# A change to a kernel

A Trainium2 kernel in raw Bass. Each change is traced through the code before it is run; then its result is given, and at the end why.

## The inputs

From the reference program:

~~~python
kernel_name = 'mk_gps_d2_gnn_r32_a1d1ba'
~~~

The reference program's inputs, by name, type and shape:

~~~text
x: float32 [3125, 256]
src: int32 [50000]
dst: int32 [50000]
edge_attr_3: float32 [50000, 3]
L0_gnn_W: float32 [256, 256]
L0_gnn_a_src: float32 [8, 32]
L0_gnn_a_dst: float32 [8, 32]
L0_gnn_edge_W: float32 [256, 3]
L0_gnn_edge_b: float32 [256]
L0_gnn_bias: float32 [256]
L0_mix_wq: float32 [256, 256]
L0_mix_wk: float32 [256, 256]
L0_mix_wv: float32 [256, 256]
L0_mix_wo: float32 [256, 256]
L0_mix_bo: float32 [256]
L0_mix_ln_k_g: float32 [64]
L0_mix_ln_k_b: float32 [64]
L0_mix_ln_v_g: float32 [64]
L0_mix_ln_v_b: float32 [64]
L0_ffn_gate_w: float32 [256, 8]
L0_ffn_gate_b: float32 [8]
L0_ffn_w1: float32 [8, 256, 1024]
L0_ffn_b1: float32 [8, 1024]
L0_ffn_w2: float32 [8, 1024, 256]
L0_ffn_b2: float32 [8, 256]
L1_gnn_W1: float32 [256, 512]
L1_gnn_att_src1: float32 [4, 128]
L1_gnn_att_dst1: float32 [4, 128]
L1_gnn_b1: float32 [512]
L1_gnn_W2: float32 [512, 256]
L1_gnn_att_src2: float32 [1, 256]
L1_gnn_att_dst2: float32 [1, 256]
L1_gnn_b2: float32 [256]
L1_mix_W_qkv: float32 [256, 384]
L1_mix_W_out: float32 [128, 256]
L1_mix_b_out: float32 [256]
L1_ffn_router_w: float32 [32, 256]
L1_ffn_router_b: float32 [32]
L1_ffn_W1: float32 [32, 256, 64]
L1_ffn_b1: float32 [32, 64]
L1_ffn_W2: float32 [32, 64, 256]
L1_ffn_b2: float32 [32, 256]
~~~

## The kernel

This version passes the check below. Parts that the changes do not touch are left out, as marked.

~~~python
from contextlib import ExitStack
import concourse.bass as bass
from concourse import mybir
F32 = mybir.dt.float32
BF16 = mybir.dt.bfloat16
I32 = mybir.dt.int32
FP8 = mybir.dt.float8e4
ALU = mybir.AluOpType
ACT = mybir.ActivationFunctionType
AX = mybir.AxisListType.X
P = 128
N = 3125
D = 256
E = 50000
NT = -(-N // P)
NLAST = N - (NT - 1) * P
NPAD = NT * P
U = 5
EB = 256
NB = -(-E // EB)
W = NB + NT - 1
SUB = EB // P
WS = W * SUB
WC = 2
WP = W // WC
# ... lines 26 to 28 left out
H0, DH0 = 8, 32
MH, MD = 4, 64
# ... lines 31 to 39 left out
ROW0 = H0 * (DH0 + 1)
# ... lines 41 to 48 left out
    def sbuf(self, name, shape, dt=F32):
        return self.stack.enter_context(self.nc.sbuf_tensor(name, shape, dt))
# ... lines 51 to 58 left out
    def sem(self, name):
        s = self.nc.alloc_semaphore(f"{self.name}_{name}")
        self.sems.append(s)
        return s
    def sem_sw(self, name):
        return self.nc.alloc_semaphore(f"{self.name}_{name}")
    def sbuf(self, name, shape, dt=F32):
        return self.stack.enter_context(self.nc.sbuf_tensor(f"{self.name}_{name}", shape, dt))
# ... lines 67 to 81 left out
def split3(step, out, value, rest):
    dve = step.engine
    step(dve.tensor_copy(out[0], value))
    step(dve.tensor_tensor(rest[0], value, out[0], ALU.subtract))
    step(dve.tensor_copy(out[1], rest[0]))
    step(dve.tensor_tensor(rest[1], rest[0], out[1], ALU.subtract))
    step(dve.tensor_copy(out[2], rest[1]))
def aligned(engine, first, last):
    return engine.bass.Fori(first, last, engines=[engine.engine], head_slot={engine.engine: 0})
class Steps:
    def __init__(self, engine, sem):
        self.engine, self.sem, self.n = engine, sem, 0
# ... lines 94 to 97 left out
def edge_items(prog, K, x, dst):
    with Stage(prog, "items") as st:
# ... lines 100 to 123 left out
        attr_parts = K.arena_b[0:WP, 3072:3072 + WC * 10 * EB // 2].bitcast(BF16).rearrange("p (c k e) -> p c k e", c=WC, k=10)
# ... lines 125 to 152 left out
        s_rows = st.sem("rows")
# ... lines 154 to 157 left out
        s_turn = st.sem("turn")
# ... lines 159 to 166 left out
        def _(sp):
# ... lines 168 to 184 left out
            planes = K.edge_rows.rearrange("g (m a e) -> (g m) a e", m=2, a=2)
# ... lines 186 to 200 left out
        def _(pool):
# ... lines 202 to 214 left out
            for c in range(WC):
                at = [bass.IndirectOffsetOnAxis(ap=b_col[:, c, a:a + 1], axis=0) for a in range(3)]
                pool.indirect_dma_start(gdst[:, c, :], None, K.dst_s, at[0]).then_inc(s_gather, 16)
                pool.indirect_dma_start(gsrc[:, c, :], None, K.src_s, at[0]).then_inc(s_gather, 16)
                for a in range(3):
                    pool.indirect_dma_start(gattr[:, c, a, :], None, K.attr_s, at[a]).then_inc(s_gather, 16)
            pool.wait_ge(s_gather, 16 * 5 * WC)
        @block.vector
        def _(dve):
# ... lines 224 to 237 left out
            dve.sem_inc(s_count, 1)
# ... lines 239 to 298 left out
def layer_norm(prog, K, name):
    with Stage(prog, name) as st:
# ... lines 301 to 307 left out
        s_xn, s_turn, s_free = st.sem("xn"), st.sem("turn"), st.sem("free")
# ... lines 309 to 337 left out
        def _(act):
            act.wait_ge(s_mom, 7)
            act.activation(std[:, :], var[:, :], ACT.Sqrt, bias=K.eps[:, 0:1]).then_inc(s_std, 1)
            with act.Fori(0, NT // U) as i:
                for j in range(U):
                    t = i * U + j
                    act.wait_ge(s_turn, t + 1)
                    act.activation(K.xn_t[:, :, bass.ds(t * P, P)], ps[:, j, 0:2, :], ACT.Copy).then_inc(s_free, 1)
# ... lines 346 to 353 left out
def order_edges(prog, K, A):
    SLOTS = NB * EB
    L = SLOTS // P
    dst = A["dst"].rearrange("b e -> (b e)")
    with Stage(prog, "order") as st:
        here = K.xn[:, 0:2, :].rearrange("p t d -> p (t d)")[:, 0:L].bitcast(I32)
        after = K.xn[:, 2:4, :].rearrange("p t d -> p (t d)")[:, 0:L].bitcast(I32)
# ... lines 361 to 367 left out
        attr = st.sbuf("attr", [P, 3])
        bits = st.sbuf("bits", [P, 1], I32)
        digit = st.sbuf("digit", [P, 1])
        hot = st.sbuf("hot", [P, P])
# ... lines 372 to 378 left out
        planes = K.arena_a[:, 5 * L:10 * L].rearrange("p (a j) -> p a j", a=5)
# ... lines 380 to 383 left out
        s_read, s_sent, s_load, s_store = (st.sem_sw(n) for n in ("read", "sent", "load", "store"))
        s_hot, s_mm, s_used, s_rank, s_step, s_split = (st.sem(n) for n in ("hot", "mm", "used", "rank", "step", "split"))
        block = st.block()
        @block.sync
        def _(sp):
# ... lines 389 to 394 left out
            sp.dma_start(K.attr_s, A["attr"]).then_inc(s_copy, 16)
            sp.wait_ge(s_copy, 48)
        @block.gpsimd
        def _(pool):
# ... lines 399 to 405 left out
            with pool.If(unsorted > 0):
                pool.wait_ge(s_copy, 48)
                for turn, (pi, ai, po, ao) in enumerate(((A["pair"], A["attr_rows"], K.pair_a, K.attr_a),
                                                         (K.pair_a, K.attr_a, K.pair_b, K.attr_b))):
                    with pool.Fori(0, L) as b:
                        pool.wait_ge(s_used, 2 * L * turn + b + 1)
                        pool.nop(nofuse=True)
                        pool.dma_start(pair[:, :], pi[bass.ds(b * P, P), :]).then_inc(s_read, 16)
                    with pool.Fori(0, L) as b:
                        pool.wait_ge(s_used, 2 * L * turn + L + b + 1)
                        pool.nop(nofuse=True)
                        pool.dma_start(pair[:, :], pi[bass.ds(b * P, P), :]).then_inc(s_read, 16)
                        pool.dma_start(attr[:, :], ai[bass.ds(b * P, P), :]).then_inc(s_load, 16)
                        pool.wait_ge(s_rank, L * turn + b + 1)
                        pool.wait_ge(s_load, 16 * (L * turn + b + 1))
                        pool.nop(nofuse=True)
                        at = bass.IndirectOffsetOnAxis(ap=rank[:, 0:1], axis=0)
                        pool.indirect_dma_start(po, at, pair[:, :], None).then_inc(s_sent, 16)
                        pool.indirect_dma_start(ao, at, attr[:, :], None).then_inc(s_sent, 16)
                        pool.wait_ge(s_sent, 32 * (L * turn + b + 1))
                        pool.nop(nofuse=True).then_inc(s_step, 1)
                pool.dma_start(pairs, K.pair_b.rearrange("(p j) a -> p j a", p=P)).then_inc(s_load, 16)
                pool.dma_start(attrs, K.attr_b.rearrange("(p j) a -> p j a", p=P)).then_inc(s_load, 16)
                pool.wait_ge(s_split, 5)
                for a, out in enumerate((K.src_s, K.dst_s)):
                    pool.dma_start(out.rearrange("b e -> (b e)").rearrange("(p j) -> p j", p=P), planes[:, a, :].bitcast(I32)).then_inc(s_store, 16)
                for a in range(3):
                    pool.dma_start(K.attr_s[a * NB:(a + 1) * NB, :].rearrange("b e -> (b e)").rearrange("(p j) -> p j", p=P),
                                   planes[:, 2 + a, :]).then_inc(s_store, 16)
# ... lines 435 to 437 left out
        def _(pe):
# ... lines 439 to 443 left out
            with pe.If(unsorted > 0):
                with pe.Fori(0, 4 * L) as b:
                    pe.wait_ge(s_hot, b + 1)
                    pe.matmul(ps_b[:, :], lhsT=tri[:, :], rhs=hot[:, :], start=True, stop=True)
                    pe.matmul(ps_n[:, :], lhsT=ones[:, :], rhs=hot[:, :], start=True, stop=True).then_inc(s_mm, 1)
            pe.nop(nofuse=True)
        @block.vector
        def _(dve):
# ... lines 452 to 459 left out
            with dve.If(unsorted > 0):
                def one_hot(turn, b, n):
# ... lines 462 to 469 left out
                    dve.tensor_scalar(hot[:, :], digit_id[:, :], digit[:, 0:1], None, ALU.is_equal).then_inc(s_hot, 1)
                    dve.wait_ge(s_mm, n + 1)
                dve.sem_inc(s_used, 1)
                for turn in range(2):
                    dve.memset(count[:, :], 0.0)
                    dve.drain()
                    with dve.Fori(0, L) as b:
# ... lines 477 to 480 left out
                        dve.nop(nofuse=True).then_inc(s_used, 1)
# ... lines 482 to 485 left out
                    with dve.Fori(0, L) as b:
# ... lines 487 to 490 left out
                        dve.tensor_tensor(spread[:, :], spread[:, :], hot[:, :], ALU.mult)
# ... lines 492 to 497 left out
                        dve.nop(nofuse=True).then_inc(s_used, 1)
                dve.wait_ge(s_load, 16 * (2 * L + 2))
                for a in range(2):
                    dve.tensor_copy(planes[:, a, :].bitcast(I32), pairs[:, :, a]).then_inc(s_split, 1)
                for a in range(3):
                    dve.tensor_copy(planes[:, 2 + a, :], attrs[:, :, a]).then_inc(s_split, 1)
                dve.wait_ge(s_split, 5)
            dve.nop(nofuse=True)
def load_rows(sp, sem, dst, rows):
    return sp.dma_start(dst, rows.partition_broadcast(P).rearrange("p a d -> p (a d)")).then_inc(sem, 16)
def project_l0(prog, K, A):
    R = DH0 + 1
    with Stage(prog, "proj0") as st:
# ... lines 511 to 520 left out
        groups = U * 2 * MH
        gsum = st.sbuf("gsum", [P, groups])
        gmean = st.sbuf("gmean", [P, groups])
        gsq = st.sbuf("gsq", [P, groups])
        gstd = st.sbuf("gstd", [P, groups])
        grstd = st.sbuf("grstd", [P, groups])
# ... lines 527 to 540 left out
        def _(sp):
# ... lines 542 to 553 left out
            with sp.Fori(0, NT) as t:
                sp.wait_ge(s_hout, t + 1)
                sp.dma_start(K.table0[bass.ds(t * P, P), 0:ROW0], K.tab0[:, t, :]).then_inc(s_table, 16)
            sp.wait_ge(s_adout, NT)
            sp.dma_start(K.table0[:, ROW0:ROW0 + H0].rearrange("(t p) h -> p t h", p=P), K.att_n[:, :, 0:H0]).then_inc(s_table, 16)
            sp.wait_ge(s_table, 16 * (NT + 1))
        @block.gpsimd
        def _(pool):
            st.clear_stale(pool)
            pool.memset(K.tab0[:, :, :].rearrange("p t (h r) -> p (t h) r", r=R)[:, :, DH0:R], 1.0).then_inc(s_ones, 1)
# ... lines 564 to 609 left out
        def _(act):
            def tile_out(t):
                act.wait_ge(s_h, t + 1)
                act.activation(K.tab0[:, t, :].rearrange("p (h r) -> p h r", r=R)[:, :, 0:DH0],
                               ps_h[:, t % 2, 0:D].rearrange("p (h d) -> p h d", d=DH0), ACT.Copy).then_inc(s_hout, 1)
                act.activation(K.att_n[:, t, :], ps_h[:, t % 2, D:D + 2 * H0], ACT.Copy).then_inc(s_adout, 1)
                act.wait_ge(s_kv, t + 1)
                act.activation(kv[:, t, :], ps_kv[:, t % 2, :], ACT.Copy).then_inc(s_kvout, 1)
# ... lines 618 to 627 left out
        def _(dve):
# ... lines 629 to 634 left out
            for a, tmp in ((0, att_w), (1, att_w2)):
                step(dve.tensor_tensor(tmp[:, :, :], w[:, :, 0:D], att[:, a, :].unsqueeze(1).broadcast_to([P, 2, D]), ALU.mult))
                dve.tensor_reduce(w[:, :, D + a * H0:D + (a + 1) * H0], tmp[:, :, :].rearrange("p k (h d) -> p k h d", h=H0),
                                  AX, ALU.add).then_inc(s_wa, 1)
            for c in range(NT // U):
                part = kv[:, c * U:(c + 1) * U, :].rearrange("p t (g d) -> p (t g) d", d=MD)
                dve.wait_ge(s_kvout, (c + 1) * U)
                step(dve.tensor_reduce(gsum[:, :], part, AX, ALU.add))
                step(dve.tensor_scalar(gmean[:, :], gsum[:, :], 1.0 / MD, None, ALU.mult))
                dve.tensor_tensor(part, part, gmean[:, :].unsqueeze(2).broadcast_to([P, groups, MD]), ALU.subtract).then_inc(s_cen, 1)
                dve.wait_ge(s_sq, c + 1)
                dve.tensor_reduce(gsq[:, :], square[:, :, :].rearrange("p t (g d) -> p (t g) d", d=MD), AX, ALU.add).then_inc(s_var, 1)
                dve.wait_ge(s_std, c + 1)
                step(dve.reciprocal(grstd[:, :], gstd[:, :]))
                dve.tensor_tensor(part, part, grstd[:, :].unsqueeze(2).broadcast_to([P, groups, MD]), ALU.mult).then_inc(s_norm, 1)
            step(dve.memset(kv_t[:, :, :], 0.0))
            dve.wait_ge(s_c, 1)
            for h in range(2):
                ins = dve.tensor_scalar(kv_t[h * MD:(h + 1) * MD, :, h * MD:(h + 1) * MD],
                                        ps_c[h * MD:(h + 1) * MD, :, h * MD:(h + 1) * MD], 1.0 / N, None, ALU.mult)
            ins.then_inc(s_bd, 1)
            dve.wait_ge(s_kvo, 1)
            dve.tensor_copy(kvo[:, :, :], ps_m[:, :, 0:D]).then_inc(s_kvos, 1)
            dve.wait_ge(s_m, 1)
            dve.tensor_copy(K.mix[:, :, :], ps_c[:, :, 0:D]).then_inc(s_kvos, 1)
            dve.wait_ge(s_kvos, 2)
# ... lines 661 to 675 stand in the diff
        enc_w = st.sbuf("enc_w", [R, D])
        enc_rest = st.sbuf("enc_rest", [R, 2, D])
# ... lines 678 to 755 stand in the diff
                        for s in range(SUB):
                            for c in range(3):
                                ins = pe.matmul(ps_hd[:, m, s, 0:D + H], lhsT=hot[:, q, edges[s]],
                                                rhs=near[:, window, c, :], start=(c == 0), stop=(c == 2))
# ... lines 760 to 801 stand in the diff
                g = i * Q + q
                dve.wait_ge(s_load[q], 32 * (i + 1))
                dve.wait_ge(s_hd, G * g + G)
                dve.tensor_scalar(hot[:, q, :], rel[:, q, :], K.iota_part[:, 0:1], None, ALU.is_equal).then_inc(s_hot, 1)
# ... lines 806 to 820 stand in the diff
                    if q + 2 < Q:
                        one_hot(i, q + 2)
                    elif not tail:
# ... lines 824 to 831 stand in the diff
            for c in range(2):
                for u in range(NT // U):
# ... lines 834 to 840 stand in the diff
            step(dve.tensor_scalar(part_is[:, 2:3], K.iota_part[0:R, :], float(2 * R // 3), None, ALU.is_ge))
            step(dve.tensor_tensor(part_is[:, 1:2], part_is[:, 0:1], part_is[:, 2:3], ALU.add))
            step(dve.tensor_scalar(part_is[:, 1:2], part_is[:, 1:2], -1.0, 1.0, ALU.mult, ALU.add))
            step(dve.tensor_scalar(enc_rows[:, :], enc_parts[:, 0, :], part_is[:, 0:1], None, ALU.mult))
# ... lines 845 to 856 stand in the diff
            turned = flat[:, 0:WS * H].rearrange("p (j c h) -> p j c h", c=C, h=H)
            view = al.rearrange("p (c j) h -> p j c h", c=C)
            for c in range(C):
# ... lines 860 to 867 stand in the diff
        q = n % Q
        if n >= Q:
            pool.wait_ge(s_free[q], 16 * (n // Q))
        for s in range(SUB):
            pool.indirect_dma_start(rows[:, q, s, :], None, table,
                                    bass.IndirectOffsetOnAxis(ap=K.src_col[:, w * SUB + s:w * SUB + s + 1], axis=0)).then_inc(K.gath[q], 16)
def store_rows(queue, K, kept, first, rows, count, s_free):
    Q = rows.shape[1]
    for n in range(count):
        q = n % Q
        queue.wait_ge(K.gath[q], K.gathered[q] + 16 * SUB * (n // Q + 1))
        queue.dma_start(kept[(first + n) * EB:(first + n + 1) * EB, :].rearrange("(s p) r -> p s r", p=P),
                        rows[:, q, :, :]).then_inc(s_free[q], 16)
    for q in range(Q):
        queue.wait_ge(s_free[q], 16 * len(range(q, count, Q)))
def count_gathered(K, n, Q):
    for q in range(Q):
        K.gathered[q] += 16 * SUB * len(range(q, n, Q))
def edge_scores_l1(prog, K, name, H, C, RW, table, kept):
    with Stage(prog, name) as st:
        G, Q, QL = 2, 5, 10
        GS = G * SUB
        T3 = NT + 3
        al = K.al[:, 0:WS * H].rearrange("p (s h) -> p s h", h=H)
        flat = K.xn[:, :, :].rearrange("p t d -> p (t d)")
        hot_bits = st.sbuf("hot", [P, QL, G * EB], BF16)
        hot = hot_bits[:, :, :].bitcast(FP8).rearrange("p q (m a e) -> p q m a e", m=G, a=2)
        spare = K.arena_a[:, K.arena_a.shape[1] - WS * T3 // 2:] if H == 1 else K.arena_b[:, 0:WS * T3 // 2]
        pick = spare.bitcast(BF16).rearrange("p (k n) -> p k n", n=T3)
        at = WS * H1
        prod = flat[:, at:at + Q * GS * H * T3].rearrange("p (q k n) -> p q k n", q=Q, k=GS)
        at += Q * GS * H1 * T3
        near = flat[:, at:at + W * H * 3 // 2].bitcast(BF16).rearrange("p (w h c) -> p w h c", h=H, c=3)
        src_terms = st.sbuf("src_terms", [P, 3, H, NT], BF16)
        dst_t = st.sbuf("dst_t", [NT, H, P])
        is_window = st.sbuf("is_window", [NT, W])
        rest = st.sbuf("rest", [P, 2, H, NT])
        near_rest = K.arena_a[:, 0:2 * H * W].rearrange("p (r h w) -> p r h w", r=2, h=H)
        held = K.arena_a[:, 2 * H * W:2 * H * W + KQ * SUB * RW].rearrange("p (q s r) -> p q s r", q=KQ, s=SUB)
# ... lines 907 to 909 left out
        s_load = [st.sem(f"load{q}") for q in range(QL)]
        s_pick = [st.sem(f"pick{c}") for c in range(2)]
        s_free = [st.sem(f"free{q}") for q in range(KQ)]
        s_terms, s_turn, s_near, s_mm, s_prod, s_red, s_fin = (
            st.sem(n) for n in ("terms", "turn", "near", "mm", "prod", "red", "fin"))
        turns = W // (G * QL)
# ... lines 916 to 918 left out
        def _(sp):
            with aligned(sp, 0, turns) as i:
                for q in range(QL):
                    g = i * QL + q
                    sp.wait_ge(s_mm, g + 1)
                    sp.dma_start(hot_bits[:, q, :], K.hots[bass.ds(g * P, P), :]).then_inc(s_load[q], 16)
        @block.scalar
        def _(act):
            first = QL * GS
            act.dma_start(pick[:, 0:first, :].rearrange("p k n -> p (k n)"), K.picks[:, 0:first * T3]).then_inc(s_pick[0], 16)
            act.dma_start(pick[:, first:, :].rearrange("p k n -> p (k n)"), K.picks[:, first * T3:]).then_inc(s_pick[1], 16)
            store_rows(act, K, kept, 0, held, early, s_free)
# ... lines 931 to 935 left out
        def _(pe):
            pe.sem_inc(s_mm, QL)
            for h in range(H):
                ins = pe.transpose(ps_t[0:NT, h * P:(h + 1) * P], K.att_n[:, :, H + h], K.ident[:, :])
            ins.then_inc(s_turn, 1)
            pe.wait_ge(s_terms, 2)
            for h in range(H):
                ins = pe.matmul(ps_n[:, h // 2, (h % 2) * W:(h % 2 + 1) * W], lhsT=dst_t[:, h, :], rhs=is_window[:, :], start=True, stop=True)
            ins.then_inc(s_near, 1)
            pe.wait_ge(s_terms, 12)
            for g in range(W // G):
                    q = g % QL
                    pe.wait_ge(s_load[q], 16 * (g // QL + 1))
                    pe.wait_ge(s_prod, g + 1)
                    for m in range(G):
                        for s in range(SUB):
                            k = m * SUB + s
                            at_k = ps[:, q % Q, k * H * T3:(k + 1) * H * T3].rearrange("p (h t) -> p h t", t=T3)
                            for c in range(3):
                                pe.matmul(at_k[:, :, 0:NT], lhsT=hot[:, q, m, 1, s * P:(s + 1) * P],
                                          rhs=src_terms[:, c, :, :], start=(c == 0), stop=(c == 2))
                            ins = pe.matmul(at_k[:, :, NT:T3], lhsT=hot[:, q, m, 0, s * P:(s + 1) * P],
                                            rhs=near[:, g * G + m, :, :], start=True, stop=True)
                    ins.then_inc(s_mm, 1)
        @block.vector
        def _(dve):
            def mask(i, q):
                g = i * QL + q
                dve.wait_ge(s_mm, g + 1 + QL)
                dve.wait_ge(s_red, g + 1)
                dve.tensor_tensor(prod[:, q % Q, :, :].rearrange("p k (h t) -> p k h t", t=T3), ps[:, q % Q, 0:GS * H * T3].rearrange("p (k h t) -> p k h t", k=GS, t=T3),
                                  pick[:, bass.ds(g * GS, GS), :].unsqueeze(2).broadcast_to([P, GS, H, T3]), ALU.mult).then_inc(s_prod, 1)
            def total(i, q):
                g = i * QL + q
                dve.wait_ge(s_prod, g + 1 + Q)
                dve.tensor_reduce(al[:, bass.ds(g * GS, GS), :].rearrange("p k h -> p (k h)") if H == 1 else al[:, bass.ds(g * GS, GS), :],
                                  prod[:, q % Q, :, :].rearrange("p k (h t) -> p (k h) t", t=T3) if H == 1 else prod[:, q % Q, :, :].rearrange("p k (h t) -> p k h t", t=T3),
                                  AX, ALU.add).then_inc(s_red, 1)
            def turn(i, head=False):
                for q in range(QL):
                    mask(i, q)
                    if q:
                        total(i, q - 1)
                    elif not head:
                        total(i - 1, QL - 1)
            step = Steps(dve, s_terms)
# ... lines 982 to 984 left out
            split3(step, [src_terms[:, c, :, :] for c in range(3)], K.att_n[:, :, 0:H].rearrange("p t h -> p h t"), [rest[:, r, :, :] for r in range(2)])
            dve.wait_ge(s_near, 1)
            if H == 1:
                split3(step, [near[:, :, 0, c] for c in range(3)], ps_n[:, 0, 0:W], [near_rest[:, r, 0, :] for r in range(2)])
            else:
                split3(step, [near[:, :, :, c].rearrange("p w (b a) -> p b a w", a=2) for c in range(3)],
                       ps_n[:, :, 0:2 * W].rearrange("p b (a w) -> p b a w", a=2),
                       [near_rest[:, r, :, :].rearrange("p (b a) w -> p b a w", a=2) for r in range(2)])
            for s in (s_prod, s_red):
                dve.sem_inc(s, Q)
# ... lines 995 to 997 left out
            with aligned(dve, 0, turns - 1) as i:
                turn(i + 1)
            total(turns - 1, QL - 1)
            dve.wait_ge(s_red, W // G + Q)
            turned = flat[:, 0:WS * H].rearrange("p (j c h) -> p j c h", c=C, h=H)
            view = al.rearrange("p (c j) h -> p j c h", c=C)
            for c in range(C):
                ins = dve.scalar_tensor_tensor(turned[:, :, c, :], view[:, :, c, :], NEG_SLOPE, view[:, :, c, :], ALU.mult, ALU.max)
            ins.then_inc(s_fin, 1)
            dve.wait_ge(s_fin, 1)
        count_gathered(K, early, KQ)
def segment_softmax(prog, K, name, H, C, keep_max=None, RW=0, table=None, kept=None):
    J = WS // C
    R, L = C * H, J * P
    G = min(4, 512 // P)
    with Stage(prog, name) as st:
        al = K.al[:, 0:WS * H].rearrange("p (s h) -> p s h", h=H)
        turn = K.xn[:, :, :].rearrange("p t d -> p (t d)")[:, 0:WS * H]
# ... lines 1016 to 1018 left out
        run = st.sbuf("run", [R, L]) if H == 1 else K.arena_b[0:R, 0:L]
# ... lines 1020 to 1028 left out
        turns = J // G
# ... lines 1030 to 1035 left out
        def _(sp):
            for pen, rows in ((pen_p, K.pen_prev), (pen_n, K.pen_next)):
                sp.dma_start(pen,
                             bass.AP(tensor=rows.tensor, offset=0, ap=[[L, C], [0, H], [1, L]])).then_inc(s_pen, 16)
            if late:
                store_rows(sp, K, kept, early, held, late, s_free)
# ... lines 1042 to 1082 left out
        def _(act):
            for g in range(turns):
                act.wait_ge(s_turn, g + 1)
                act.activation(score[:, g * G * P:(g + 1) * G * P], ps_in[0:R, g % 2, 0:G * P], ACT.Copy).then_inc(s_score, 1)
            act.wait_ge(s_diff, 1)
            act.activation(score[:, :], score[:, :], ACT.Exp).then_inc(s_exp, 1)
            def put(out, b):
                act.activation(out, ps_in[:, b % 2, 0:G * R].rearrange("p (j c h) -> p c j h", j=G, h=H), ACT.Copy).then_inc(s_out, 1)
# ... lines 1091 to 1093 left out
            if keep_max is not None:
                kept = keep_max.rearrange("p (c j) h -> p c j h", j=J)
# ... lines 1096 to 1098 left out
                act.activation(keep_max[:, :, H], K.last_col[:, :], ACT.Copy).then_inc(s_out, 1)
# ... lines 1100 to 1135 left out
def aggregate(prog, K, name, H, RW, table, kept, acc, extra):
# ... lines 1137 to 1139 left out
    with Stage(prog, name) as st:
        U2, QH, J = 4, 5, J1
# ... lines 1142 to 1144 left out
        al = K.al[:, 0:WS * H].rearrange("p (s h) -> p s h", h=H)
        xn = K.xn[:, :, :].rearrange("p t d -> p (t d)")
# ... lines 1147 to 1150 left out
        hot = st.sbuf("hot", [P, QH, SUB, P])
        ps = st.psum("ps", [P, U2, B, 512])
        s_gath, gathered = K.gath, list(K.gathered)
# ... lines 1154 to 1156 left out
        rows, landed = {}, {}
# ... lines 1158 to 1166 left out
        def _(sp):
            for n, w in enumerate(STAGED):
                if n >= QS:
                    sp.wait_ge(s_sum, STAGED[n - QS] + 1)
                sp.dma_start(rows[w][:, :, 0:RW], kept[n * EB:(n + 1) * EB, :].rearrange("(s p) r -> p s r", p=P)).then_inc(s_rows[n % QS], 16)
        @block.gpsimd
        def _(pool):
# ... lines 1174 to 1177 left out
            for n, w in enumerate(direct):
                if n >= QD:
                    pool.wait_ge(s_sum, direct[n - QD] + 1)
                for s in range(SUB):
                    pool.indirect_dma_start(rows[w][:, s, 0:RW], None, table,
                                            bass.IndirectOffsetOnAxis(ap=K.src_col[:, w * SUB + s:w * SUB + s + 1], axis=0)).then_inc(s_gath[n % QD], 16)
        @block.scalar
        def _(act):
            for w in range(W):
                act.wait_ge(*landed[w][0:2])
                act.activation(rows[w][:, :, RW:RW + X], extra[:, w * SUB:(w + 1) * SUB, :], ACT.Copy).then_inc(s_act, 1)
# ... lines 1189 to 1194 left out
        def _(pe):
            if B * part > RW + X:
                pe.wait_ge(s_pad, QD + QS)
            for w in range(W):
# ... lines 1199 to 1201 left out
                if w >= U2:
                    pe.wait_ge(s_acc, w - U2 + 2)
# ... lines 1204 to 1209 left out
        def _(dve):
            def message(i, j):
                w = i * J + j
                dve.tensor_tensor(hot[:, j % QH, :, :], K.iota_row[:, :].unsqueeze(1).broadcast_to([P, SUB, P]),
                                  K.rel_col[:, bass.ds(w * SUB, SUB)].unsqueeze(2).broadcast_to([P, SUB, P]), ALU.is_equal).then_inc(s_ready, 1)
# ... lines 1215 to 1219 left out
            def add(i, j):
# ... lines 1221 to 1225 left out
                dve.tensor_tensor(out, out, ps[:, j % U2, :, 0:part], ALU.add).then_inc(s_acc, 1)
# ... lines 1227 to 1238 left out
            dve.wait_ge(s_acc, W + 1)
        for q in range(QD):
            K.gathered[q] += 16 * SUB * (len(direct) // QD)
def aggregate_l0(prog, K):
    H, acc, blank = H0, K.acc0, K.slots1
    R = DH0 + 1
    with Stage(prog, "sum0") as st:
        Q, U2 = 5, 4
        J = Q * U2
        AHEAD = 2
        al = K.al[:, 0:WS * H].rearrange("p (s h) -> p s h", h=H)
        rows = st.sbuf("rows", [P, Q, SUB, ROW0])
        hot = st.sbuf("hot", [P, Q, SUB, P])
        away = st.sbuf("away", [P, 2, SUB, P])
        one = st.sbuf("one", [P, 1])
# ... lines 1254 to 1258 left out
        s_one, s_away, s_hot, s_msg0, s_msg1, s_sum, s_acc = (st.sem(n) for n in ("one", "away", "hot", "msg0", "msg1", "sum", "acc"))
        turns = W // J
        block = st.block()
        @block.sync
        def _(sp):
            with aligned(sp, 0, turns) as i:
                for j in range(J):
                    w, q = i * J + j, j % Q
                    sp.wait_ge(s_sum, w + 1)
                    sp.dma_start(rows[:, q, :, :], K.edge_h0[bass.ds(w * EB, EB), :].rearrange("(s p) r -> p s r", p=P)).then_inc(s_rows[q], 16)
        @block.scalar
        def _(act):
# ... lines 1271 to 1273 left out
            def distance(i, j):
                w = i * J + j
                act.wait_ge(s_hot, w + 1)
# ... lines 1277 to 1279 left out
            def one_hot(i, j):
# ... lines 1281 to 1283 left out
                act.activation(hot[:, q, :, :], away[:, j % 2, :, :], ACT.Relu, bias=one[:, 0:1], scale=-1.0).then_inc(s_hot, 1)
            act.sem_inc(s_hot, 2)
            act.wait_ge(s_one, 1)
# ... lines 1287 to 1308 left out
        def _(pe):
            pe.sem_inc(s_sum, Q)
# ... lines 1311 to 1351 left out
    R = DH0 + 1
# ... lines 1353 to 1410 left out
def route_l0(prog, K, A):
    FAR = 1.0e6
    with Stage(prog, "route0") as st:
# ... lines 1414 to 1419 left out
        logits, tmp, hot, before, placed = (st.sbuf(n, [P, NT, E0]) for n in ("logits", "tmp", "hot", "before", "placed"))
        total, upto = st.sbuf("total", [P, NT, E0]), st.sbuf("upto", [P, NT, E0])
        best, pick, esum, prob, place, kept, slot, far, away = (
# ... lines 1423 to 1425 left out
        s_w, s_const, s_logits, s_dve, s_hot, s_count = (st.sem(n) for n in ("w", "const", "logits", "dve", "hot", "count"))
# ... lines 1427 to 1452 left out
        def _(pe):
# ... lines 1454 to 1460 left out
            flat = hot[:, :, :].rearrange("p t e -> p (t e)")
# ... lines 1462 to 1503 left out
def experts_l0(prog, K, A):
# ... lines 1505 to 1507 left out
    with Stage(prog, "moe0") as st:
# ... lines 1509 to 1511 left out
        rows = [a[:, at + e * M * D:at + (e + 1) * M * D].rearrange("p (m d) -> p m d", m=M) for e in range(2)]
# ... lines 1513 to 1520 left out
        T3, QR, LAG = NT + 3, 8, 3
# ... lines 1522 to 1525 left out
        hot = hot_bits.bitcast(FP8)
        groups = W // 2
# ... lines 1528 to 1530 left out
        s_pick, s_picks, s_hot = st.sem("pick"), st.sem_sw("picks"), st.sem("hot")
# ... lines 1532 to 1537 left out
        def _(sp):
            sp.dma_start(b1[:, :], A["f0_b1"]).then_inc(s_b, 16)
            load_rows(sp, s_b, b2[:, :, :].rearrange("p e d -> p (e d)"), A["f0_b2"])
            def load(e, j):
                sp.dma_start(rows[j][:, 0:M - 1, :], K.slots[bass.ds(e * CAP, (M - 1) * P), :].rearrange("(m p) d -> p m d", p=P)).then_inc(s_in[j], 16)
                sp.dma_start(rows[j][0:size[-1], M - 1, :], K.slots[bass.ds(e * CAP + (M - 1) * P, size[-1]), :]).then_inc(s_in[j], 16)
# ... lines 1544 to 1665 left out
def project_l1(prog, K, A):
    R = DH1 + 1
    with Stage(prog, "proj1") as st:
# ... lines 1669 to 1675 left out
        s_w, s_wa, s_dve, s_one, s_h, s_a, s_row, s_att = (st.sem(n) for n in ("w", "wa", "dve", "one", "h", "a", "row", "att"))
# ... lines 1677 to 1729 left out
def linear_attention_l1(prog, K, A):
    KD = LH * LD
    with Stage(prog, "mix1") as st:
# ... lines 1733 to 1739 left out
        G = -(-N // 512)
# ... lines 1741 to 1855 left out
def middle_l1(prog, K, A):
    R = DH1 + 1
    HW = H1 * DH1
    with Stage(prog, "mid1") as st:
# ... lines 1860 to 1876 left out
        s_one, s_weights = st.sem("one"), st.sem("weights")
# ... lines 1878 to 2034 left out
def route_l1(prog, K, A):
    with Stage(prog, "route1") as st:
        shape = [P, NT, E1]
        WIDE = NT * E1
# ... lines 2039 to 2044 left out
        logits, tmp, hot, total = (K.al[:, k * WIDE:(k + 1) * WIDE].rearrange("p (t e) -> p t e", e=E1) for k in range(4))
        upto, before, placed = (K.arena_b[:, k * WIDE:(k + 1) * WIDE].rearrange("p (t e) -> p t e", e=E1) for k in range(3))
# ... lines 2047 to 2050 left out
        which = st.sbuf("which", [P, T1])
        ps_l = st.psum("ps_l", [P, 2, 512])
        ps_c = st.psum("ps_c", [P, 2, 2, 512])
        s_w, s_const, s_logits, s_dve, s_hot, s_count, s_slot = (st.sem(n) for n in ("w", "const", "logits", "dve", "hot", "count", "slot"))
# ... lines 2055 to 2075 left out
        def _(pe):
# ... lines 2077 to 2083 left out
            flat = hot.rearrange("p t e -> p (t e)")
# ... lines 2085 to 2123 left out
def experts_l1(prog, K, A):
    with Stage(prog, "moe1") as st:
        Q, U2 = 4, 2
# ... lines 2127 to 2131 left out
        rows, w, xs_t, h_t, y = tile.values()
# ... lines 2133 to 2137 left out
        s_b, s_one, s_t, s_xt, s_h, s_ht, s_y, s_yb = (st.sem(n) for n in ("b", "one", "t", "xt", "h", "ht", "y", "yb"))
        turns = T1 // Q
# ... lines 2140 to 2170 left out
            def turn(i, head=False, tail=False):
                for q in range(Q):
                    if q + 1 < Q:
                        turn_rows(i, q + 1)
                    elif not tail:
                        turn_rows(i + 1, 0)
                    up(i, q)
                    if q:
                        down(i, q - 1)
                    elif not head:
                        down(i - 1, Q - 1)
# ... lines 2182 to 2191 left out
        def _(act):
            def load(i, q):
                j = i * Q + q
                act.wait_ge(s_y, j + 1)
                act.dma_start(rows[:, q, :], K.slots1[bass.ds(j * P, P), :]).then_inc(s_in[q], 16)
# ... lines 2197 to 2200 left out
            def turn(i, tail=False):
                for q in range(Q):
                    j = i * Q + q
                    if q + 2 < Q:
                        load(i, q + 2)
                    elif not tail:
                        load(i + 1, q + 2 - Q)
                    expert = act.value_load(K.expert_at[0:1, bass.ds(j, 1)], min_val=0, max_val=E1 - 1)
                    act.wait_ge(s_h, j + 1 + Q)
                    act.wait_ge(s_y, j + 1)
                    act.activation(h_t[0:F1, q, :], ps_h[0:F1, q % U2, 0:P], ACT.Relu, bias=b1[:, bass.ds(expert, 1)]).then_inc(s_ht, 1)
# ... lines 2212 to 2227 left out
            def turn(i, tail=False):
                for q in range(Q):
                    if q + 1 < Q:
                        turned(i, q + 1)
                    elif not tail:
                        turned(i + 1, 0)
                    if isinstance(i, int) and i * Q + q == 0:
                        continue
                    back = (i, q - 1) if q else (i - 1, Q - 1)
                    result(*back, stored=not (isinstance(i, int) and back[0] == 0))
# ... lines 2238 to 2283 left out
def stages(prog, K, A, out):
# ... lines 2285 to 2299 left out
    for H, C, RW, table, kept, acc in ((H1, C1, H1 * (DH1 + 1), K.table1, K.kept1, K.acc1),
                                       (1, C2, D + 1, K.table2, K.kept2, K.acc2)):
        keep = K.al[:, WS * H:WS * (2 * H + 1)].rearrange("p (s h) -> p s h", h=H + 1)
# ... lines 2303 to 2314 left out
def build(nc, A, out):
    with ExitStack() as stack:
        prog = Program(nc, stack)
        K = Keep()
        K.x = prog.sbuf("x", [P, NT, D])
        K.xn = prog.sbuf("xn", [P, NT, D])
        K.xn_t = prog.sbuf("xn_t", [P, 2, NPAD])
        K.ident = prog.sbuf("ident", [P, P])
        K.iota_row = prog.sbuf("iota_row", [P, P])
        K.iota_part = prog.sbuf("iota_part", [P, 1])
        K.eps = prog.sbuf("eps", [P, 1])
        K.src_col = prog.sbuf("src_col", [P, WS], I32)
        K.rel_col = prog.sbuf("rel_col", [P, WS])
        K.last_col = prog.sbuf("last_col", [P, WS])
        K.hi_col = prog.sbuf("hi_col", [P, WS], BF16)
        K.window = prog.sbuf("window", [P, W], I32)
        K.src_s = prog.dram("src_s", [NB, EB], I32)
        K.dst_s = prog.dram("dst_s", [NB, EB], I32)
        K.attr_s = prog.dram("attr_s", [3 * NB, EB])
        K.pair_a, K.pair_b = (prog.dram(f"pair_{n}", [NB * EB, 2], I32) for n in "ab")
        K.attr_a, K.attr_b = (prog.dram(f"attr_{n}", [NB * EB, 3]) for n in "ab")
        K.slots1 = prog.dram("slots1", [T1 * P, D])
        K.y_slots1 = prog.dram("y_slots1", [T1 * P, D])
        K.expert_at = prog.sbuf("expert_at", [P, T1], I32)
        K.slots = prog.dram("slots", [E0 * CAP, D])
        K.key_flat = prog.dram("key_flat", [WS * P + 2])
        K.attr_parts = prog.dram("attr_parts", [ENC_ROWS // 3, W * EB], BF16)
        K.edge_rows = prog.dram("edge_rows", [W // 2, 2 * 2 * EB], BF16)
        K.pen_prev = prog.dram("pen_prev", [WS * P])
        K.pen_next = prog.dram("pen_next", [WS * P])
        K.table0 = prog.dram("table0", [NPAD, ROW0 + H0])
        K.edge_h0 = prog.dram("edge_h0", [W * EB, ROW0])
        K.arena_a = prog.sbuf("arena_a", [P, NT * 526])
        K.arena_b = prog.sbuf("arena_b", [P, NT * H0 * (DH0 + 1)])
        K.tab0 = K.arena_b[:, :].rearrange("p (t r) -> p t r", t=NT)
        K.acc0 = K.arena_a[:, 0:NT * H0 * (DH0 + 1)].rearrange("p (t r) -> p t r", t=NT)
        K.al = prog.sbuf("al", [P, WS * (2 * H1 + 1)])
        K.slot_to = prog.sbuf("slot_to", [P, NT], I32)
        K.slot_from = prog.sbuf("slot_from", [P, NT], I32)
        K.gate = prog.sbuf("gate", [P, NT])
        K.y_slots = prog.dram("y_slots", [E0 * CAP, D])
        K.table1 = prog.dram("table1", [NPAD, H1 * (DH1 + 1)])
        K.table2 = prog.dram("table2", [NPAD, D + 1])
        K.hots = prog.dram("hots", [W // 2 * P, 2 * EB], BF16)
        K.picks = prog.dram("picks", [P, WS * (NT + 3)], BF16)
        K.kept1 = prog.dram("kept1", [len(STAGED) * EB, H1 * (DH1 + 1)])
        K.kept2 = prog.dram("kept2", [len(STAGED) * EB, D + 1])
        width = H1 * (DH1 + 1) + H1 + 1
        K.acc1 = K.arena_a[:, 0:NT * (width + width % 2)].rearrange("p (t c) -> p t c", t=NT)
        K.acc2 = K.arena_a[:, 0:NT * (D + 3)].rearrange("p (t c) -> p t c", t=NT)
        K.tab2 = K.arena_b[:, 0:NT * (D + 1)].rearrange("p (t c) -> p t c", t=NT)
        K.att_n = prog.sbuf("att_n", [P, NT, 2 * H0])
        K.mix = prog.sbuf("mix", [P, 2, D])
        K.gath = [nc.alloc_semaphore(f"gath{q}") for q in range(8)]
        K.gathered = [0] * 8
# ... lines 2370 to 2417 left out
~~~

## The check

Each version is built for the chip and then run in the instruction-level simulator with its race detector on. The run must end, and the outputs must be finite and agree with the reference within bounds. A version can fail by a data race, a semaphore race, a deadlock, NaN or inf, wrong values, a read of memory that it has not written, or a refusal by the build. The simulator fills memory that was never written with NaN and refuses most reads of bytes that still belong to an earlier tile.

## Change 1, to the kernel above

~~~diff
--- before.py
+++ after.py
@@ -661,15 +661,16 @@
 def edge_scores_l0(prog, K, A):
     H, C = H0, C0
     with Stage(prog, "score0") as st:
-        G, Q, U2 = 2, 5, 2
+        G, Q, U2, QR = 2, 5, 2, 6
         GS = G * SUB
         R = ENC_ROWS
         al = K.al[:, 0:WS * H].rearrange("p (s h) -> p s h", h=H)
         near = K.arena_a[:, 0:NT * 3 * (D + H) // 2].bitcast(BF16).rearrange("p (t c d) -> p t c d", t=NT, c=3)
+        near_h = [near[:, :, c, :].rearrange("p t (h r) -> p t h r", h=H) for c in range(3)]
         flat = K.xn[:, :, :].rearrange("p t d -> p (t d)")
         al2 = flat[:, 0:WS * H].rearrange("p (s h) -> p s h", h=H)
-        enc = flat[:, WS * H:WS * H + U2 * SUB * D].rearrange("p (u n) -> p u n", u=U2)
-        prod = flat[:, WS * H + U2 * SUB * D:WS * H + 2 * U2 * SUB * D].rearrange("p (u n) -> p u n", u=U2)
+        enc = flat[:, WS * H:WS * H + U2 * SUB * ROW0].rearrange("p (u n) -> p u n", u=U2)
+        prod = flat[:, WS * H + U2 * SUB * ROW0:WS * H + 2 * U2 * SUB * ROW0].rearrange("p (u n) -> p u n", u=U2)
         rel = st.sbuf("rel", [P, Q, G * EB], BF16)
         hot = st.sbuf("hot", [P, Q, G * EB], BF16)
         attr = st.sbuf("attr", [R, Q, G * EB], BF16)
@@ -678,78 +679,75 @@
         enc_parts = st.sbuf("enc_parts", [R, 3, D], BF16)
         enc_rows = st.sbuf("enc_rows", [R, D], BF16)
         part_is = st.sbuf("part_is", [R, 3])
-        rows = K.arena_b[:, 0:Q * GS * (ROW0 + H)].rearrange("p (q k r) -> p q k r", q=Q, k=GS)
-        idx = st.sbuf("idx", [P, Q, GS], I32)
+        rows = K.arena_b[:, 0:QR * GS * (ROW0 + H)].rearrange("p (q k r) -> p q k r", q=QR, k=GS)
         rest = st.sbuf("rest", [P, 2, NT, H])
         ps_en = st.psum("ps_en", [P, U2, 512])
         ps_hd = st.psum("ps_hd", [P, U2, SUB, 512])
         s_load = [st.sem(f"load{q}") for q in range(Q)]
         s_gath, gathered = K.gath, list(K.gathered)
-        s_hot, s_al, s_fin, s_idx, s_terms, s_encw, s_en, s_hd, s_enc, s_prod, s_red = (
-            st.sem(n) for n in ("hot", "al", "fin", "idx", "terms", "encw", "en", "hd", "enc", "prod", "red"))
+        s_hot, s_fin, s_copied, s_one, s_terms, s_encw, s_en, s_hd, s_enc, s_prod, s_red = (
+            st.sem(n) for n in ("hot", "fin", "copied", "one", "terms", "encw", "en", "hd", "enc", "prod", "red"))
         s_round, s_rest = st.sem("round"), st.sem("rest")
-        s_kept = [st.sem(f"kept{q}") for q in range(Q)]
+        s_kept = [st.sem(f"kept{q}") for q in range(QR)]
         h = K.tab0[:, :, :].rearrange("p t (h r) -> p t h r", h=H)[:, :, :, 0:DH0]
-        by_head = [near[:, :, c, 0:D].rearrange("p t (h d) -> p t h d", h=H) for c in range(3)]
+        by_head = [near_h[c][:, :, :, 0:DH0] for c in range(3)]
         h_rest = flat[:, 0:NT * D].rearrange("p (t h d) -> p t h d", t=NT, h=H)
         turns = W // (G * Q)
+        groups = turns * Q
+        LATE = 2
         block = st.block()
         @block.sync
         def _(sp):
-            def load(i, q):
-                g = i * Q + q
-                sp.wait_ge(s_hot, g + 1)
-                planes = K.edge_rows[bass.ds(g, 1), :].rearrange("g (m a e) -> g m a e", m=G, a=2)[:, :, 0, :]
+            def load(g):
+                q = g % Q
+                if g >= Q:
+                    sp.wait_ge(s_hot, g - Q + 1)
+                    sp.wait_ge(s_en, G * (g - Q + 1))
+                planes = K.edge_rows[g:g + 1, :].rearrange("g (m a e) -> g m a e", m=G, a=2)[:, :, 0, :]
                 sp.dma_start(rel[:, q, :].rearrange("p (m e) -> p m e", m=G),
                              planes.partition_broadcast(P).rearrange("p g m e -> p (g m) e")).then_inc(s_load[q], 16)
-            def keep(i, q):
-                g = i * Q + q
-                sp.wait_ge(s_gath[q], gathered[q] + 16 * GS * (i + 1))
-                sp.dma_start(K.edge_h0[bass.ds(g * GS * P, GS * P), :].rearrange("(k p) r -> p k r", p=P),
+                sp.dma_start(attr[:, q, :], bass.AP(tensor=K.attr_parts.tensor, offset=g * (G * EB), ap=[[0, 3], [W * EB, R // 3], [1, G * EB]])).then_inc(s_load[q], 16)
+            def keep(g):
+                q = g % QR
+                sp.wait_ge(s_gath[q], gathered[q] + 16 * GS * (g // QR + 1))
+                sp.dma_start(K.edge_h0[g * GS * P:(g + 1) * GS * P, :].rearrange("(k p) r -> p k r", p=P),
                              rows[:, q, :, 0:ROW0]).then_inc(s_kept[q], 16)
             sp.dma_start(enc_w[:, :], A["g0_enc"]).then_inc(s_encw, 16)
-            for q in range(Q):
-                sp.sem_inc(s_kept[q], 16)
-            for q in range(Q):
-                load(0, q)
-            keep(0, 0)
-            with aligned(sp, 1, turns) as i:
-                for q in range(Q):
-                    load(i, q)
-                    if q + 1 < Q:
-                        keep(i - 1, q + 1)
-                    else:
-                        keep(i, 0)
-            for q in range(1, Q):
-                keep(turns - 1, q)
-            for q in range(Q):
-                sp.wait_ge(s_kept[q], 16 * (turns + 1))
+            for g in range(Q):
+                load(g)
+            for g in range(groups):
+                keep(g)
+                if g + Q < groups:
+                    load(g + Q)
+            for q in range(QR):
+                sp.wait_ge(s_kept[q], 16 * len(range(q, groups, QR)))
         @block.gpsimd
         def _(pool):
             st.clear_stale(pool)
             pool.wait_ge(s_rest, NT // U)
-            with aligned(pool, 0, turns) as i:
-                for q in range(Q):
-                    pool.wait_ge(s_idx, i * Q + q + 1)
-                    pool.wait_ge(s_kept[q], 16 * (i + 1))
-                    pool.nop(nofuse=True)
-                    for k in range(GS):
-                        pool.indirect_dma_start(rows[:, q, k, :], None, K.table0[:, :],
-                                                bass.IndirectOffsetOnAxis(ap=idx[:, q, k:k + 1], axis=0)).then_inc(s_gath[q], 16)
+            for g in range(groups):
+                q = g % QR
+                if g >= QR:
+                    pool.wait_ge(s_copied, g - QR + 1)
+                    pool.wait_ge(s_kept[q], 16 * (g // QR))
+                for k in range(GS):
+                    pool.indirect_dma_start(rows[:, q, k, :], None, K.table0[:, :],
+                                            bass.IndirectOffsetOnAxis(ap=K.src_col[:, g * GS + k:g * GS + k + 1], axis=0)).then_inc(s_gath[q], 16)
         @block.tensor
         def _(pe):
             pe.sem_inc(s_hd, G * Q)
+            pe.wait_ge(s_one, 1)
             pe.wait_ge(s_terms, SPLITS0)
             pe.wait_ge(s_round, 3 * (NT // U))
             with aligned(pe, 0, turns) as i:
                 for q in range(Q):
                     g = i * Q + q
-                    pe.wait_ge(s_hot, g + 1 + Q)
+                    pe.wait_ge(s_hot, g + 1)
                     for m in range(G):
                         w = g * G + m
                         window = pe.value_load(K.window[0:1, bass.ds(w, 1)], min_val=0, max_val=NT - 1)
                         edges = [slice(m * EB + s * P, m * EB + (s + 1) * P) for s in range(SUB)]
-                        pe.wait_ge(s_al, w + G * Q - 1)
+                        pe.wait_ge(s_prod, w + 1)
                         for s in range(SUB):
                             ins = pe.matmul(ps_en[:, m, s * D:(s + 1) * D], lhsT=attr[:, q, edges[s]], rhs=enc_rows[:, :], start=True, stop=True)
                         ins.then_inc(s_en, 1)
@@ -760,42 +758,28 @@
                         ins.then_inc(s_hd, 1)
         @block.scalar
         def _(act):
-            def sources(i, q):
-                g = i * Q + q
-                act.wait_ge(s_al, G * g + G)
-                act.activation(idx[:, q, :], K.src_col[:, bass.ds(g * GS, GS)], ACT.Copy).then_inc(s_idx, 1)
-            def load_attributes(i, q):
-                g = i * Q + q
-                act.wait_ge(s_hd, G * g + G)
-                act.dma_start(attr[:, q, :], bass.AP(tensor=K.attr_parts.tensor, offset=g * (G * EB), ap=[[0, 3], [W * EB, R // 3], [1, G * EB]])).then_inc(s_load[q], 16)
             def encode(i, q):
                 for m in range(G):
                     w = (i * Q + q) * G + m
                     act.wait_ge(s_en, w + 1)
-                    act.wait_ge(s_prod, w + 1)
-                    act.activation(enc[:, m, :], ps_en[:, m, :], ACT.Relu).then_inc(s_enc, 1)
-            act.sem_inc(s_enc, U2)
-            for q in range(3):
-                sources(0, q)
-                load_attributes(0, q)
+                    act.activation(enc[:, m, :].rearrange("p (k r) -> p k r", r=DH0 + 1)[:, :, 0:DH0],
+                                   ps_en[:, m, :].rearrange("p (k d) -> p k d", d=DH0), ACT.Relu).then_inc(s_enc, 1)
+            def sources(g):
+                q = g % QR
+                act.wait_ge(s_gath[q], gathered[q] + 16 * GS * (g // QR + 1))
+                act.activation(al2[:, g * GS:(g + 1) * GS, :], rows[:, q, :, ROW0:ROW0 + H], ACT.Copy).then_inc(s_copied, 1)
             for c in range(3):
                 for u in range(NT // U):
                     if c:
                         act.wait_ge(s_rest, (c - 1) * (NT // U) + u + 1)
                     t = slice(u * U, (u + 1) * U)
                     act.activation(by_head[c][:, t], (h_rest if c else h)[:, t], ACT.Copy).then_inc(s_round, 1)
-            def turn(i, tail=False):
-                for q in range(Q):
-                    if q + 3 < Q:
-                        sources(i, q + 3)
-                        load_attributes(i, q + 3)
-                    elif not tail:
-                        sources(i + 1, q + 3 - Q)
-                        load_attributes(i + 1, q + 3 - Q)
-                    encode(i, q)
-            with aligned(act, 0, turns - 1) as i:
-                turn(i)
-            turn(turns - 1, tail=True)
+            for g in range(groups):
+                encode(g // Q, g % Q)
+                if g >= LATE:
+                    sources(g - LATE)
+            for g in range(groups - LATE, groups):
+                sources(g)
         @block.vector
         def _(dve):
             def one_hot(i, q):
@@ -806,15 +790,12 @@
             def scores(i, q, m):
                 w = (i * Q + q) * G + m
                 dve.wait_ge(s_hd, w + 1 + G * Q)
-                dve.wait_ge(s_enc, w + 1 + U2)
+                dve.wait_ge(s_enc, w + 1)
                 dve.wait_ge(s_red, w + 1)
                 dve.tensor_tensor(prod[:, m, :].rearrange("p (s d) -> p s d", s=SUB), enc[:, m, :].rearrange("p (s d) -> p s d", s=SUB),
-                                  ps_hd[:, m, :, 0:D], ALU.mult).then_inc(s_prod, 1)
-                dve.wait_ge(s_gath[q], gathered[q] + 16 * GS * (i + 1))
-                dve.tensor_tensor(al2[:, bass.ds(w * SUB, SUB), :], ps_hd[:, m, :, D:D + H],
-                                  rows[:, q, m * SUB:(m + 1) * SUB, ROW0:ROW0 + H], ALU.add).then_inc(s_al, 1)
+                                  ps_hd[:, m, :, 0:ROW0], ALU.mult).then_inc(s_prod, 1)
                 dve.wait_ge(s_prod, w + 1 + U2)
-                dve.tensor_reduce(al[:, bass.ds(w * SUB, SUB), :], prod[:, m, :].rearrange("p (s h d) -> p s h d", s=SUB, d=DH0),
+                dve.tensor_reduce(al[:, bass.ds(w * SUB, SUB), :], prod[:, m, :].rearrange("p (s h r) -> p s h r", s=SUB, h=H),
                                   AX, ALU.add).then_inc(s_red, 1)
             def turn(i, tail=False):
                 for q in range(Q):
@@ -824,8 +805,6 @@
                         one_hot(i + 1, q + 2 - Q)
                     for m in range(G):
                         scores(i, q, m)
-            dve.sem_inc(s_hot, Q)
-            dve.sem_inc(s_al, G * Q)
             dve.sem_inc(s_prod, U2)
             dve.sem_inc(s_red, U2)
             step = Steps(dve, s_terms)
@@ -834,7 +813,7 @@
                     dve.wait_ge(s_round, c * (NT // U) + u + 1)
                     t = slice(u * U, (u + 1) * U)
                     dve.tensor_tensor(h_rest[:, t], (h_rest if c else h)[:, t], by_head[c][:, t], ALU.subtract).then_inc(s_rest, 1)
-            split3(step, [near[:, :, c, D:D + H] for c in range(3)], K.att_n[:, :, H:2 * H], [rest[:, r, :, :] for r in range(2)])
+            split3(step, [near_h[c][:, :, :, DH0] for c in range(3)], K.att_n[:, :, H:2 * H], [rest[:, r, :, :] for r in range(2)])
             dve.wait_ge(s_encw, 16)
             split3(step, [enc_parts[:, c, :] for c in range(3)], enc_w[:, :], [enc_rest[:, r, :] for r in range(2)])
             step(dve.tensor_scalar(part_is[:, 0:1], K.iota_part[0:R, :], float(R // 3), None, ALU.is_lt))
@@ -845,12 +824,13 @@
             for c in (1, 2):
                 step(dve.scalar_tensor_tensor(enc_rows[:, :], enc_parts[:, c, :], part_is[:, c:c + 1], enc_rows[:, :], ALU.mult, ALU.add))
             assert step.n == SPLITS0
+            dve.memset(enc.rearrange("p u (k r) -> p (u k) r", r=DH0 + 1)[:, :, DH0:DH0 + 1], 1.0).then_inc(s_one, 1)
             one_hot(0, 0)
             one_hot(0, 1)
             with aligned(dve, 0, turns - 1) as i:
                 turn(i)
             turn(turns - 1, tail=True)
-            dve.wait_ge(s_al, W + G * Q)
+            dve.wait_ge(s_copied, groups)
             dve.wait_ge(s_red, W + U2)
             dve.tensor_tensor(al[:, :, :], al[:, :, :], al2[:, :, :], ALU.add).then_inc(s_fin, 1)
             dve.wait_ge(s_fin, 1)
@@ -860,8 +840,8 @@
                 ins = dve.scalar_tensor_tensor(turned[:, :, c, :], view[:, :, c, :], NEG_SLOPE, view[:, :, c, :], ALU.mult, ALU.max)
             ins.then_inc(s_fin, 1)
             dve.wait_ge(s_fin, 2)
-        for q in range(Q):
-            K.gathered[q] += 16 * GS * turns
+        for q in range(QR):
+            K.gathered[q] += 16 * GS * len(range(q, groups, QR))
 def gather_rows(pool, K, table, rows, windows, s_free):
     Q = rows.shape[1]
     for n, w in enumerate(windows):
~~~

### Trace

1. The diff, hunk by hunk.
- Setup: `QR = 6`; `near_h` views with 33 columns per head; `enc` and `prod` widened to `U2 * SUB * ROW0`; `rows` has QR slots; `idx` is gone.
- Semaphores: `s_al`, `s_idx` out; `s_copied`, `s_one` in; six `s_kept`.
- SP: static loads of `rel` and `attr`, static keeps.
- Pool: static gathers indexed by `K.src_col`.
- PE: waits `s_one`, `s_hot` at g+1, `s_prod` at w+1.
- Act: strided `encode` and `sources(g)` into `al2`.
- DVE: product over 264 columns, reduce over 33, terms at column `DH0`, a memset of ones in `enc`, new final wait.
- `K.gathered` is updated for six slots.

2. Sizes. NT=25, W=220, WS=440, H=8, ROW0=264. `K.xn` has 6400 columns. `al2` takes 0:3520, `enc` 3520:4576, `prod` 4576:5632, so all fit. `rows` takes 6·4·272 = 6528 of `arena_b`'s 6600. `near` is still 9900 columns of `arena_a`. `turns` = 22, `groups` = 110. `K.gath` has eight entries, so slot 5 exists.

3. Layout of the arithmetic. `rhs=near[:, window, c, :]` gives 264 columns as 8 heads of 33, which fit one 512-column PSUM bank. Column 32 of each head is the `att_n` term from `split3(step, [near_h[c][:, :, :, DH0] ...`. `enc` has 16 groups of 33 per m, the Relu fills 32, and column 32 is the 1.0. The product summed over 33 gives the score plus that term, and `al2` adds the gathered term. The values are as before; `prod` is contiguous (528 per m), and its rearrangement to s=2, h=8, r=33 fits.

4. Who orders reuse of `rows`? Gather g=6 uses slot 0, waiting `s_copied` ≥ 1 and `s_kept[0]` ≥ 16. Act copied group 0 and SP stored it, so both readers are finished, and both have passed their `s_gath[0]` wait at 64. At g=60 the waits are 55 and 160, with the same meaning. At g=109, slot 1, they are 104 and 288. SP's closing waits are 19·16 for slots 0 and 1 and 18·16 for the others, matching the keeps.
The first gathers overwrite `tab0`; `pool.wait_ge(s_rest, NT // U)` is 5, after the c=0 subtracts, each of which waited for act's read of the same tiles. That closes.

5. `attr` and `rel` slots. `load(g)` for g≥5 waits `s_hot` ≥ g-4 and `s_en` ≥ 2(g-4), meaning group g-5 was compared and its `attr` was used. Both DMAs raise `s_load[q]`, and `one_hot` waits 32·(i+1), the full count. PE reads `attr` after `s_hot` ≥ g+1, which follows that wait. For `hot`, `s_hd` starts at 10, so G·g+G proves group g-5 done.

6. PSUM and `enc` reuse. PE waits `s_prod` ≥ w+1 with two preset, so product w-2 is finished; it read `ps_hd` m and followed `s_enc` ≥ w-1, so `ps_en` m was read too. Act overwrites `enc` m after `s_en` ≥ w+1, which comes behind the same product. For w=0, 1, 219 the counts are 1, 2, 220 against presets of 2. No gap.

7. Can it hang? Gather g needs `sources(g-6)`, hence `encode(g-4)`, hence `load(g-4)`, which SP issues after `keep(g-9)`. DVE's `one_hot` for g+2 needs `load(g+2)`, issued after `keep(g-3)`, hence gather g-3 and `sources(g-9)`. Act at `encode(g)` has first passed `sources(g-3)`. Every dependency goes to an older group, and the tail issues the last two `sources`. No cycle appears.

8. The new memset of `enc`. Whose bytes are those before it? `h_rest = flat[:, 0:NT * D]` covers all 6400 columns, including 3520:4576. Act reads it at c=1 and c=2: `(h_rest if c else h)[:, t]`. At c=2, u=2 covers columns 2560:3840 and u=3 covers 3840:5120, so those two reads include the bytes of `enc`.
The c=2 reads raise `s_round` to 13 for u=2 and 14 for u=3. DVE's waits are `dve.wait_ge(s_round, c * (NT // U) + u + 1)` with c at most 1, so the greatest value is 10.

9. Does anything between that loop and the memset supply the missing order? The printed lines are two `split3` calls, `dve.wait_ge(s_encw, 16)` on SP's DMA, and steps on `part_is` and `enc_rows`. Those count on `s_terms`, raised by DVE's own steps. None depends on act's c=2 copies. The only wait for 15 is `pe.wait_ge(s_round, 3 * (NT // U))` on PE, and DVE waits for no PE result before `dve.memset(enc.rearrange(...)[:, :, DH0:DH0 + 1], 1.0)`. `s_one` orders later users behind the memset, not the memset behind act's reads.
The Trainium skill's architecture page says that engines run in parallel and synchronize only through semaphores. Act's read of column 3552 (3520 + 32) at c=2, u=2 and DVE's write of it are therefore unordered.

10. Is the same true of the other overlays? `prod` is first written after `s_hd` passes its preset, which requires PE to have seen `s_round` 15. `al2` is written by act behind encodes that follow PE's wait. Both are ordered; the memset is the only early overwrite. In time, a dozen or more small DVE steps may let act finish first, in which case values would stay right, but that is timing rather than a dependency.

11. Forecast: slots, counts, layout and progress hold. The uncovered access is the memset of ones against act's third rounding read of `h_rest`. The forecast is a report by the race detector on `K.xn`; the residual doubt is whether a detector keyed to elapsed timing would let it go.

Verdict before the run: it fails with a data race (chance of passing: 14 in 100).

### Result

The version failed with a data race.

~~~text
RaceCondition: Single-core race (core 0)
WRITE(xn) without proper synchronization with prior op READ(xn) which is Activation instruction #134, but this WRITE is only synchronized with Activation instructions through #131.
Prior Instruction I-4316 : ACT Activation wait:S[score0_rest]>=8 out=[dt.bfloat16@arena_a_set+8448:[[26300, 128], [792, 5], [33, 8], [1, 32]]] in=[dt.float32@xn_set+2560:[[6400, 128], [1, 1280]], 0, 1, 0] func=ActivationFunctionType.Copy  update:S[score0_round]++1
Current Instruction I-5040 : DVE Memset wait:S[score0_terms]>=17 out=[dt.float32@xn_set+3552:[[6400, 128], [33, 32]]] mode=Const constant=1065353216  update:S[score0_one]++1
~~~

## Trying a fix

Steps 8 and 9 found this. Activation #134, with `score0_rest` at 8 and xn+2560, is the c=2, u=2 copy; DVE's `score0_round` wait of 10 covers only through #131. The memset at xn+3552 needs a DVE wait for all 15 copies.

~~~diff
--- before.py
+++ after.py
@@ -825,4 +825,5 @@
                 step(dve.scalar_tensor_tensor(enc_rows[:, :], enc_parts[:, c, :], part_is[:, c:c + 1], enc_rows[:, :], ALU.mult, ALU.add))
             assert step.n == SPLITS0
+            dve.wait_ge(s_round, 3 * (NT // U))
             dve.memset(enc.rearrange("p u (k r) -> p (u k) r", r=DH0 + 1)[:, :, DH0:DH0 + 1], 1.0).then_inc(s_one, 1)
             one_hot(0, 0)
~~~

The wait for 15 puts the memset behind act's u=2 and u=3 reads at c=2, and through `s_rest` behind DVE's own writes of those bytes. Act's fifteen copies need only `s_rest` up to 10, which DVE raises earlier in its stream, so no cycle arises. No space or count changes. The residual risk is a second fault beyond the memset, in the static gathers, the stores or a later stage, which the first stop hid. Chance of passing: 86 in 100.

The patched version passed the check.

The pass confirms that the wait for 15 removes the reported race and that this check meets no later fault; the patched version was not run on a chip. The patch cures the fault and keeps the whole change. A wait for 14 would already cover u=2 and u=3, so the wait for 15 gives up only the overlap of DVE's memset and first one-hots with act's last copy, u=4.

## Why change 1 failed

The deciding rule is the missing order between two engines on the same bytes. The Trainium skill's architecture page supports it: engines synchronize only through semaphores, and unsynchronized access is a real hazard.

The passing kernel had no such memset. ScalarE itself first wrote `enc`, after its wait on `s_en`, and the first `prod` write waited on `s_hd` beyond its preset, both behind PE's `s_round` wait.

If the memset came first on a chip, ScalarE would round 1.0 in place of a residual. How likely that timing is, is not run.

The trace in hindsight. Steps 8 and 9 decided it, by the right cause, which the message confirms. Recounted: 110 groups give 19 keeps for slots 0 and 1 and 18 for the others; `enc` covers 3520:4576. The result settles step 11's doubt: the detector asks for an order, not a favourable time. The read at u=3, columns 3840:5120, lacks an order too, though the message names only u=2; the patch covers both. The head of DVE's rounding loop, `for c in range(2):`, is printed in the kernel, and its c=1 limit agrees with the message.

To carry over. When a write is added into a buffer laid over scratch, check that the writing engine waits, directly or through a chain of semaphores, for every other engine's last access to those bytes; a wait held by a third engine orders the write only if the writer also waits for something which that engine signals after its wait.
